# A change to a kernel

A Trainium2 kernel in raw Bass. Each change is traced through the code before it is run; then its result is given, and at the end why.

## The inputs

From the reference program:

~~~python
kernel_name = 'mk_macaron_d2_jaxref_r8_be6ae6'
~~~

The reference program's inputs, by name, type and shape:

~~~text
L0_attn_x: float32 [16, 512, 128]
L0_attn_WQ: float32 [128, 128]
L0_attn_WK: float32 [128, 128]
L0_attn_WV: float32 [128, 128]
L0_ffn_Wg: float32 [128, 8]
L0_ffn_bg: float32 [8]
L0_ffn_W1: float32 [8, 128, 512]
L0_ffn_b1: float32 [8, 512]
L0_ffn_W2: float32 [8, 512, 128]
L0_ffn_b2: float32 [8, 128]
L1_attn_W_in: float32 [512, 128]
L1_attn_conv_w1: float32 [256, 4]
L1_attn_conv_b1: float32 [256]
L1_attn_conv_w2: float32 [256, 4]
L1_attn_conv_b2: float32 [256]
L1_attn_conv_gates: float32 [2]
L1_attn_W_x: float32 [96, 256]
L1_attn_W_dt: float32 [256, 64]
L1_attn_b_dt: float32 [256]
L1_attn_A_log: float32 [256, 16]
L1_attn_D_param: float32 [256]
L1_attn_W_out: float32 [128, 256]
L1_ffn_gate_w: float32 [128, 8]
L1_ffn_w1: float32 [8, 128, 512]
L1_ffn_b1: float32 [8, 512]
L1_ffn_w2: float32 [8, 512, 128]
L1_ffn_b2: float32 [8, 128]
L1_ffn_gamma: float32 [128]
L1_ffn_beta: float32 [128]
~~~

## The kernel

This version passes the check below. Parts that the changes do not touch are left out, as marked.

~~~python
import concourse.bass as bass
from concourse import mybir
from contextlib import ExitStack
F32 = mybir.dt.float32
BF16 = mybir.dt.bfloat16
I32 = mybir.dt.int32
U32 = mybir.dt.uint32
ALU = mybir.AluOpType
ACT = mybir.ActivationFunctionType
AX = mybir.AxisListType
P = 128
BATCH, SEQ, D = 16, 512, 128
TOKENS = BATCH * SEQ
TILES = TOKENS // P
SEQ_TILES = SEQ // P
EXPERTS, TOPK, HIDDEN = 8, 2, 512
FT = HIDDEN // P
BLOCK = 256
# ... lines 19 to 25 stand in the diff
NOWHERE = TOPK * TOKENS
SPREAD = BLOCK // P
SIGN = EXPERTS
BASE = SIGN + TOPK * EXPERTS
MIDDLE = BASE + TOPK * EXPERTS
EIGHT = MIDDLE + EXPERTS
NUMBER = EIGHT + EXPERTS
SMALL = NUMBER + NBLK
PACK = HIDDEN + FT * D + FT
# ... lines 35 to 37 left out
INNER, STATES, RANK, TAPS = 256, 16, 64, 4
DT = INNER // P
PAD = 2 * (TAPS - 1)
class Chain:
    def __init__(self, eng, sem):
        self.eng, self.sem, self.n, self.base = eng, sem, 0, None
    def turn(self, i, per, turns):
        self.base, self.start, self.per, self.turns = i * per, self.n, per, turns
# ... lines 46 to 48 left out
        self.base = None
    def link(self, ins):
        ins.then_inc(self.sem, 1)
        self.n += 1
        at = self.n
        yield
        self.eng.wait_ge(self.sem, at if self.base is None else self.base + at)
# ... lines 56 to 58 left out
    for part in parts:
# ... lines 60 to 62 left out
    for part in parts:
        yield from part
def weave(*parts):
    parts = list(parts)
    while parts:
        for part in list(parts):
            if next(part, parts) is parts:
                parts.remove(part)
class Between:
    def __init__(self):
        self.parts = []
# ... lines 74 to 77 left out
    def end(self, part):
        if part in self.parts:
# ... lines 80 to 85 left out
        for part in list(self.parts):
# ... lines 87 to 99 left out
    def sb(self, n, shape, dtype=F32):
        return self.ctx.enter_context(self.nc.sbuf_tensor(f"{self.name}_{n}", shape, dtype))
# ... lines 102 to 115 left out
def sequences(eng, body, chain=None, links=0, steps=BATCH, tail=1):
    turns = (steps - 3 - tail) // 2
# ... lines 118 to 128 left out
class Norm:
    def __init__(self, st, k, name, double=False, tiles=SEQ_TILES, cut=None):
# ... lines 131 to 136 left out
    def dve_stats(self, nc, chain, s):
        chain.eng.sem_inc(self.begun, 1)
        t0, T = self.cut(s)
        st, m, o, v, w = self.stats[:, 0:T, :], self.mean[:, 0:T], self.odd[:, 0:T], self.var[:, 0:T], self.shifted[:, :, 0:T]
# ... lines 141 to 147 left out
        yield from chain.link(nc.vector.scalar_tensor_tensor(out=o, in0=o, scalar=0.25, in1=o, op0=ALU.mult, op1=ALU.mult))
        yield from chain.link(nc.vector.scalar_tensor_tensor(out=v, in0=v, scalar=1.0 / D, in1=o, op0=ALU.mult, op1=ALU.add))
# ... lines 150 to 163 left out
        yield from chain.link(nc.vector.scalar_tensor_tensor(out=newton, in0=root, scalar=-0.5, in1=root, op0=ALU.mult, op1=ALU.mult))
        yield from chain.link(nc.vector.tensor_tensor(newton, newton, shifted, ALU.mult))
        yield from chain.link(nc.vector.scalar_tensor_tensor(out=rstd, in0=newton, scalar=1.5, in1=root, op0=ALU.add, op1=ALU.mult))
# ... lines 167 to 175 left out
class Router:
    def __init__(self, st, k, first, psT, psL, psP, sizes=None, ring=False):
        self.k, self.first, self.psT, self.psL, self.psP = k, first, psT, psL, psP
        self.sizes, self.whole = sizes, sizes is not None and not ring
# ... lines 180 to 185 left out
        self.zeroed, self.tabled, self.counted = st.sem("r_zeroed"), st.sem("r_tabled"), st.sem("r_counted")
# ... lines 187 to 199 left out
    def rows(self, s, b):
        t0, T = self.cut(s)
        return self.xn[:, 0, t0:t0 + T, :] if self.whole else self.xn[:, b, 0:T, :]
# ... lines 203 to 207 left out
    def free(self, eng, b, turn):
        if self.sizes and not self.whole:
            if turn > 0:
                eng.wait_ge(self.scattered[b], self.sent(b, turn))
        elif not self.whole and not (isinstance(turn, int) and turn == 0):
            eng.wait_ge(self.scattered[b], turn * (TOPK * self.tiles * 16))
# ... lines 214 to 219 left out
    def act_rows_half(self, nc, act, s, b, h):
        if h == 0:
            self.free(act, b, s // 2)
        self.norm.act_apply(nc, act, self.rows(s, b), s, self.halves(s)[h]).then_inc(self.normed, 1)
# ... lines 224 to 253 left out
    def act_rows(self, nc, act, s, b, turn):
        self.free(act, b, turn)
        self.norm.act_apply(nc, act, self.rows(s, b), s).then_inc(self.normed, 1)
# ... lines 257 to 274 left out
    def act_1(self, nc, act, s, b):
# ... lines 276 to 279 left out
        else:
            nc.scalar.activation(self.xnT[:, 0:n], self.psT(b)[:, 0:n], ACT.Identity, scale=self.k.gamma[:, :], bias=self.k.beta[:, :]).then_inc(self.turned, 1)
# ... lines 282 to 285 left out
    def dve_2a(self, nc, dve, chain, s, b):
# ... lines 287 to 293 left out
        nc.vector.tensor_tensor(L, src, self.wide(top, T), ALU.subtract).then_inc(self.centred, 1)
# ... lines 295 to 298 left out
    def dve_2b(self, nc, dve, chain, s, b):
# ... lines 300 to 312 left out
        nc.vector.tensor_tensor(self.hot_bf[:, 0:T, :], hot, self.all4(k.small[:, SIGN:SIGN + TOPK * EXPERTS], T), ALU.mult).then_inc(self.chosen, 1)
# ... lines 314 to 317 left out
    def pe_2(self, nc, pe, s, b):
        psP, W, T = self.psP(b), TOPK * EXPERTS, self.cut(s)[1]
# ... lines 320 to 326 left out
    def dve_2c(self, nc, dve, chain, s, b):
        k, W, T = self.k, TOPK * EXPERTS, self.cut(s)[1]
        psP, pos, row = self.psP(b), self.pos[:, 0:T, :], self.row[:, 0:T, :]
        dve.wait_ge(self.placed, s + 1)
        yield from chain.link(nc.vector.tensor_tensor(pos, psP[:, 0:T * W].rearrange("p (t c) -> p t c", t=T), self.all4(self.run[:, :], T), ALU.add))
        nc.vector.tensor_tensor(self.run[:, :], psP[:, T * W:(T + 1) * W], self.run[:, :], ALU.add).then_inc(self.counted, 1)
        yield from chain.link(nc.vector.tensor_tensor(pos, pos, self.hot[:, 0:T, :], ALU.mult))
        yield from chain.link(nc.vector.tensor_reduce(row, pos.rearrange("p t (c e) -> p t c e", c=TOPK), AX.X, ALU.add))
        nc.vector.tensor_copy(self.ids(s, b), row.rearrange("p t c -> p (t c)")).then_inc(self.rowed, 1)
    def dve_start(self, nc):
        return nc.vector.tensor_copy(self.run[:, :], self.k.small[:, BASE:BASE + TOPK * EXPERTS])
    def links(self):
        return (3, 2, 11 + 2, 3) if self.first else (3 + 1, 1, 11 + 2, 3)
    def pool_start(self, pool):
        self.last_row = pool.to_reg(DUMP - 1)
# ... lines 342 to 344 left out
    def pool_one(self, pool, s, b, i):
        if i == 0:
            pool.wait_ge(self.rowed, s + 1)
            pool.sem_inc(self.taken, 1)
        pool.indirect_dma_start(out=self.k.xslots[:, :], out_offset=bass.IndirectOffsetOnAxis(ap=self.ids(s, b)[:, i:i + 1].bitcast(U32), axis=0),
# ... lines 350 to 369 stand in the diff
            chain(nc.vector.tensor_scalar(length[:, :], length[:, :], float(CAPACITY), None, ALU.min))
# ... lines 371 to 402 stand in the diff
        else:
            for b in range(2):
                sp.wait_ge(self.scattered[b], self.sent(b, len(self.sizes)) if self.sizes else TILES // 2 * TOPK * 16)
# ... lines 406 to 416 stand in the diff
def clear_rows(nc, rows):
    rows = rows.rearrange("p (r d) -> p r d", d=ROW)
    nc.vector.memset(rows[:, :, 0:D], 0.0)
    nc.vector.memset(rows[:, :, D + 1:], 0.0)
    return nc.vector.memset(rows[:, :, D:D + 1], float(NOWHERE))
class Take:
    def __init__(self, st, k, source, tiles=SEQ_TILES, cut=None):
# ... lines 424 to 426 left out
        self.store = st.sb("t_rows", [P, 2, tiles, TOPK * D])
    def load(self, eng, s):
        t0, T = self.cut(s)
        if s >= 2:
            eng.wait_ge(self.taken, s - 1)
        rows = self.source[t0 * TOPK * P:(t0 + T) * TOPK * P, :].rearrange("(t p c) d -> p t (c d)", p=P, c=TOPK)
        eng.dma_start(self.store[:, s % 2, 0:T, :], rows).then_inc(self.arrived[s % 2], 16)
# ... lines 434 to 442 left out
    def dve_sum(self, nc, dve, s, total):
        t0, T = self.cut(s)
        x = self.k.X[:, bass.ds(t0, T), :]
        dve.wait_ge(self.summed, s + 1)
        nc.vector.tensor_tensor(x, x, total[:, 0:T * D].rearrange("p (a d) -> p a d", a=T), ALU.add).then_inc(self.taken, 1)
        dve.wait_ge(self.taken, s + 1)
    def dve(self, nc, dve, chain, s, b, turn):
        t0, T = self.cut(s)
        x = self.k.X[:, bass.ds(t0, T), :]
        dve.wait_ge(self.arrived[b], turn * 16 + 16)
        for c in range(TOPK):
            yield from chain.link(nc.vector.tensor_tensor(x, x, self.store[:, b, 0:T, c * D:(c + 1) * D], ALU.add))
        dve.sem_inc(self.taken, 1)
STEPS = [SEQ_TILES, SEQ_TILES] + [2 * SEQ_TILES] * (TILES // SEQ_TILES // 2 - 1)
def route_stage(nc, k, name, source, first, x=None, here=(), blank=(), w=None):
    with Stage(nc, name) as st:
        st.sems.extend(here)
        psT, psL, psP = st.pb("psT", [P, 2 * SEQ_TILES * P]), st.pb("psL", [P, 2, BANK]), st.pb("psP", [P, BANK])
# ... lines 461 to 467 stand in the diff
        if w:
            tap, gmax = st.sb("tap", [P, 2, TAPS, INNER]), st.sb("gmax", [P, 1])
        last = len(STEPS) - 1
        block = st.block()
        @block.vector
        def _(dve):
# ... lines 474 to 476 left out
            clear_rows(nc, empty[:, :]).then_inc(cleared, 1)
# ... lines 478 to 495 left out
            if w:
# ... lines 497 to 503 left out
                nc.vector.tensor_scalar(k.gates[:, :], k.gates[:, :], gmax[:, :], None, ALU.subtract).then_inc(gated, 1)
# ... lines 505 to 549 left out
        def _(sp):
# ... lines 551 to 559 left out
            for y in blank:
                whole = y.rearrange("(p a r) d -> p a (r d)", p=P, r=BLOCK // D)
                sp.dma_start(whole, nothing[:, :].rearrange("p (a d) -> p a d", a=1).to_broadcast([P, NOWHERE * D // P // BLOCK, BLOCK])).then_inc(blanked, 16)
# ... lines 563 to 568 left out
def end_stage(nc, k, source, out):
    with Stage(nc, "end") as st:
        rows = st.sb("rows", [P, BATCH, SEQ_TILES, TOPK * D])
# ... lines 572 to 576 left out
        def _(sp):
            for s in range(BATCH):
                both = source[s * SEQ * TOPK:(s + 1) * SEQ * TOPK, :].rearrange("(t p c) d -> p t (c d)", p=P, c=TOPK)
                sp.dma_start(rows[:, s, :, :], both).then_inc(arrived[s], 16)
        @block.vector
        def _(dve):
            def add(s, c, signal):
                nc.vector.tensor_tensor(of(s), of(s), rows[:, s, :, c * D:(c + 1) * D], ALU.add).then_inc(signal, 1)
# ... lines 585 to 595 left out
def load_rows(eng, k, x, here, s):
    t0, T = sum(STEPS[:s]), STEPS[s]
    eng.dma_start(k.X[:, t0:t0 + T, :], x[t0 * P:(t0 + T) * P, :].rearrange("(t p) d -> p t d", p=P)).then_inc(here[s], 16)
def load_stage(nc, k, x, here, consts, l0_bg, gate_w, gamma, beta):
    with Stage(nc, "load") as st:
        loaded, zeroed, cleared = map(st.sem, ("loaded", "zeroed", "cleared"))
        empty = st.sb("empty", [P, SPREAD * ROW])
# ... lines 603 to 607 left out
        def _(pool):
            nc.gpsimd.iota(token_i[:, :], pattern=[[TOPK * P, TILES]], base=0, channel_multiplier=TOPK)
            nc.gpsimd.iota(slot_i[:, :], pattern=[[1, SPREAD]], base=0, channel_multiplier=SPREAD).then_inc(counted, 1)
        @block.sync
        def _(sp):
            wide = lambda v: v.rearrange("(a e) -> a e", a=1)
            for dst, src in ((raw[:, :], consts[:, P:4 * P]), (k.ident[:, :], consts[:, 0:P]), (k.small[:, :], consts[:, 36 * P:]),
                             (k.bg[:, :], wide(l0_bg).to_broadcast([P, EXPERTS])), (k.gamma[:, :], gamma.rearrange("(p a) -> p a", a=1)),
                             (k.beta[:, :], beta.rearrange("(p a) -> p a", a=1)), (k.gate_w[:, 0, :], gate_w[0]), (k.gate_w[:, 1, :], gate_w[1])):
# ... lines 617 to 621 left out
        def _(act):
            act.wait_ge(cleared, 1)
            act.dma_start(k.xslots[DUMP:DUMP + BLOCK, :].rearrange("(p r) d -> p (r d)", p=P), empty[:, :]).then_inc(zeroed, 16)
            act.wait_ge(zeroed, 16)
        @block.vector
        def _(dve):
            nc.vector.memset(k.ones[:, :], 1.0)
            clear_rows(nc, empty[:, :]).then_inc(cleared, 1)
# ... lines 630 to 636 stand in the diff
def blocks_stage(nc, k, name, pack, down_bias, gelu, target, affine=False):
    with Stage(nc, name) as st:
        sem, sb, pb = st.sem, st.sb, st.pb
        w_ready = [sem(f"w_ready{i}") for i in range(RING)]
        x_ready = [sem(f"x_ready{i}") for i in range(RING)]
        stored = [sem(f"stored{i}") for i in range(RING)]
        x_flipped, xT_ready, h_summed, h_ready, y_summed, y_biased, y_ready, weighed, g_ready, sent = map(
            sem, ("x_flipped", "xT_ready", "h_summed", "h_ready", "y_summed", "y_biased", "y_ready", "weighed", "g_ready", "sent"))
        W = sb("W", [P, RING, PACK])
        b2 = sb("b2", [P, RING, 1, D])
        xs = sb("xs", [P, RING, SPREAD, ROW])
        to_row = sb("to_row", [P, RING, SPREAD], I32)
        first_g, gate = sb("first_g", [P, 2, SPREAD]), sb("gate", [P, 2, SPREAD])
        xT = sb("xT", [P, 2, BLOCK])
        H = sb("H", [P, 2, FT, BLOCK])
        yr = sb("yr", [P, RING, SPREAD, D])
        psX = pb("psX", [P, BANK])
# ... lines 654 to 668 stand in the diff
            def load(j, q, waits):
                r = sp.value_load(k.block_row[0:1, bass.ds(j, 1)], min_val=0, max_val=DUMP)
                e = sp.value_load(k.owner[0:1, bass.ds(j, 1)], min_val=0, max_val=EXPERTS - 1)
# ... lines 672 to 678 stand in the diff
                sp.dma_start(b2[:, q, 0, :], down_bias[bass.ds(e, 1), :].to_broadcast([P, D])).then_inc(w_ready[q], 16)
            for q in range(RING):
                load(q, q, False)
# ... lines 682 to 706 stand in the diff
                b = q % 2
# ... lines 708 to 723 stand in the diff
        @block.scalar
        def _(act):
            def one(j, q):
# ... lines 727 to 765 stand in the diff
            meant(0, 0, 0)
            turns(dve, one)
def attention_stage(nc, k, wqkv, source):
    with Stage(nc, "att") as st:
        sem, sb, pb = st.sem, st.sb, st.pb
# ... lines 771 to 773 left out
            sem, ("scored", "topped", "exped", "p_flipped", "p_turned", "summed", "added", "holed", "cleared"))
        W = sb("W", [P, 3, P])
        xn = sb("xn", [P, 4, D])
        xnT = sb("xnT", [P, SEQ])
        QT, KT = sb("QT", [P, 2, SEQ]), sb("KT", [P, 2, SEQ])
# ... lines 779 to 785 stand in the diff
        psR = pb("psR", [P, SEQ])
        G = Take(st, k, source)
        groups = [[s] for s in range(2)] + [[s, s + 1] for s in range(2, BATCH, 2)]
        pairs = [[s, s + 1] for s in range(0, BATCH - 4, 2)] + [[s] for s in range(BATCH - 4, BATCH)]
        tiles_of = lambda lists: [len(one) * SEQ_TILES for one in lists]
        N = Norm(st, k, "n", tiles=2 * SEQ_TILES, cut=lambda g: (groups[g][0] * SEQ_TILES, len(groups[g]) * SEQ_TILES))
        R = Router(st, k, True, None, lambda b: psR[:, 0:8 * EXPERTS], lambda b: psR[:, 256:], tiles_of(pairs), ring=True)
        group_of = {s: g for g, one in enumerate(groups) for s in one}
        ends = {one[-1]: g for g, one in enumerate(pairs)}
# ... lines 795 to 800 left out
        def _(sp):
            sp.dma_start(W[:, :, :], wqkv).then_inc(w_ready, 16)
# ... lines 803 to 811 left out
        def _(pe):
# ... lines 813 to 820 left out
            def project_k(s):
                pe.wait_ge(turned, s + 1)
                nc.tensor.matmul(psT[:, :], W[:, 1, :], xnT[:, :], start=True, stop=True).then_inc(k_summed, 1)
            def project_q(s):
                if s > 0:
                    pe.wait_ge(v_ready, s)
                nc.tensor.matmul(psQ[:, :], W[:, 0, :], xnT[:, :], start=True, stop=True).then_inc(q_summed, 1)
# ... lines 828 to 925 left out
        def _(act):
# ... lines 927 to 952 left out
            def body(s, b):
                due, fresh = ends.get(s - 2), ends.get(s - 1)
                for i in range(ST):
# ... lines 956 to 959 left out
                    nc.scalar.activation(E[:, i % 2, 0:n], S[:, i % 2, 0:n], ACT.Exp, bias=ntop[:, i:i + 1], scale=SCALE,
                                         accum_out=total[:, i:i + 1]).then_inc(exped, 1)
# ... lines 962 to 1010 left out
        def _(dve):
            chain = Chain(dve, linked)
            clear_rows(nc, empty[:, :]).then_inc(cleared, 1)
# ... lines 1014 to 1097 left out
def scan_stage(nc, k, source):
    with Stage(nc, "ssm") as st:
        sem, sb, pb = st.sem, st.sb, st.pb
# ... lines 1101 to 1107 left out
        v, rest = sb("v", [P, DT, SEQ]), sb("rest", [P, DT, SEQ])
        RA, RH, RP = 4, 4, 4
        dA, H, HC = (sb(n, [P, r, DT, SEQ]) for n, r in (("dA", RA), ("H", RH), ("HC", RP)))
        ST, NB = SEQ_TILES, STATES
        SKIP = 10
# ... lines 1113 to 1119 stand in the diff
        G, N = Take(st, k, source), Norm(st, k, "n")
        R = Router(st, k, False, lambda b: psR[:, :], lambda b: psR[:, 0:4 * EXPERTS], lambda b: psR[:, 256:])
        linked, setup, closed, normed, flipped, turned, fronted, emptied, z_fronted, z_done, silu_done, mixes, mixed = map(
            sem, "linked setup closed normed flipped turned fronted emptied z_fronted z_done silu_done mixes mixed".split())
        projected, low_ready, one_ready, dt_summed, v_half, v_ready, abs_ready, u_ready, l_ready, rest_ready, sized, delta_ready, ux_ready = map(
            sem, "projected low_ready one_ready dt_summed v_half v_ready abs_ready u_ready l_ready rest_ready sized delta_ready ux_ready".split())
        dA_ready, dBx_half, dBx_done, h_half, h_ready, hc_ready, y_summed, y_ready, out_summed, added, cleared = map(
            sem, "dA_ready dBx_half dBx_done h_half h_ready hc_ready y_summed y_ready out_summed added cleared".split())
# ... lines 1128 to 1130 left out
        fronts = [psX[:, 0, :], psX[:, 1, :], ux[:, 0, :], ux[:, 1, :]], [psY[:, 0, :], psY[:, 1, :]]
        def at_least(eng, signal, count):
            if count > 0:
                eng.wait_ge(signal, count)
        @block.sync
        def _(sp):
            def spread(s, b):
# ... lines 1138 to 1141 left out
                for c in range(CHUNKS):
                    if s > 0 or c >= SLOTS:
                        sp.wait_ge(hc_ready, s * NB + (c - SLOTS + 1) * CHUNK)
                    sp.dma_start(BC[:, c % SLOTS, :, :, :], both[:, :, c * CHUNK:(c + 1) * CHUNK, :].to_broadcast([P, 2, CHUNK, SEQ])).then_inc(bc_ready[c % SLOTS], 16)
# ... lines 1146 to 1153 left out
        def _(pe):
# ... lines 1155 to 1211 left out
            def out(s, to=psR):
                pe.wait_ge(y_ready, s + 1)
# ... lines 1214 to 1223 left out
            def total(s, b, n):
# ... lines 1225 to 1262 left out
            for s in range(BATCH):
                b = s % 2
                before, after, later, older = there(s - 1), there(s + 1), there(s + 2), there(s - 2)
# ... lines 1266 to 1317 left out
        def _(act):
# ... lines 1319 to 1321 left out
            def empty(s, g, front):
# ... lines 1323 to 1397 left out
            for s in range(BATCH):
                b = s % 2
                before, after, later, older = there(s - 1), there(s + 1), there(s + 2), there(s - 2)
# ... lines 1401 to 1447 left out
        def _(pool):
            R.pool_start(pool)
            for s in range(BATCH):
                for n in range(NB if s < LAST else NB - 1):
                    pool.wait_ge(h_ready, s * NB + n + 1)
                    pool.wait_ge(dBx_done, s * NB + n + 2)
                    at_least(pool, y_summed, s * NB + n - RP + 1)
                    nc.gpsimd.tensor_tensor(HC[:, n % RP, :, :], H[:, n % RH, :, :], BC[:, n // CHUNK % SLOTS, 1, n % CHUNK:n % CHUNK + 1, :].to_broadcast([P, DT, SEQ]), ALU.mult).then_inc(hc_ready, 1)
# ... lines 1456 to 1461 left out
        def _(dve):
# ... lines 1463 to 1469 left out
            def correct(s):
                dve.wait_ge(one_ready, s + 1)
                nc.vector.scalar_tensor_tensor(out=rest[:, :, :], in0=rest[:, :, :], scalar=-1.0, in1=soft, op0=ALU.add, op1=ALU.subtract, reverse1=True).then_inc(rest_ready, 1)
# ... lines 1473 to 1483 left out
            def gated(s, b):
                dve.wait_ge(y_summed, s * NB + NB)
                dve.wait_ge(z_done, s * DT + DT)
                nc.vector.tensor_tensor(v[:, :, :], psY[:, :, :], zs[:, b, :, :], ALU.mult).then_inc(y_ready, 1)
            def close():
                for dt in range(DT):
                    dve.wait_ge(h_half if dt == 0 else h_ready, BATCH * NB)
                    at_least(dve, y_summed, BATCH * NB - RP)
                    nc.vector.tensor_tensor(HC[:, (NB - 1) % RP, dt, :], H[:, (NB - 1) % RH, dt, :], BC[:, (CHUNKS - 1) % SLOTS, 1, CHUNK - 1, :], ALU.mult).then_inc(closed, 1)
# ... lines 1493 to 1497 left out
            def state(s, n):
# ... lines 1499 to 1505 left out
                nc.vector.tensor_tensor(psX[:, 0, :], ux[:, 0, :], BC[:, c % SLOTS, 0, n % CHUNK, :], ALU.mult).then_inc(dBx_half, 1)
# ... lines 1507 to 1510 left out
                nc.vector.tensor_tensor(psX[:, 1, :], ux[:, 1, :], BC[:, c % SLOTS, 0, n % CHUNK, :], ALU.mult).then_inc(dBx_done, 1)
# ... lines 1512 to 1517 left out
                nc.vector.tensor_tensor_scan(H[:, n % RH, 0, :], dA[:, n % RA, 0, :], psX[:, 0, :], 0.0, ALU.mult, ALU.add).then_inc(h_half, 1)
                dve.wait_ge(dBx_done, m + 1)
                nc.vector.tensor_tensor_scan(H[:, n % RH, 1, :], dA[:, n % RA, 1, :], psX[:, 1, :], 0.0, ALU.mult, ALU.add).then_inc(h_ready, 1)
# ... lines 1521 to 1532 left out
            for s in range(BATCH):
                b = s % 2
                before, after, later, older = there(s - 1), there(s + 1), there(s + 2), there(s - 2)
# ... lines 1536 to 1566 left out
            clear_rows(nc, empty).then_inc(cleared, 1)
# ... lines 1568 to 1573 left out
def macaron_kernel(nc, x, consts, l0_pack, l1_pack, l0_b2, l1_b2, wqkv, l0_bg, l0_wg, l1_wg, gamma, beta, w_in, taps, w_x, w_dt, w_out, col, conv_gates, out):
    k = Core()
    with ExitStack() as ctx:
        sb = lambda n, s, t=F32: ctx.enter_context(nc.sbuf_tensor(n, s, t))
        k.X = sb("X", [P, TILES, D])
        k.ident = sb("ident", [P, P])
        k.ident_bf = sb("ident_bf", [P, P], BF16)
        k.before = sb("before", [P, P], BF16)
        k.causal = sb("causal", [P, P], BF16)
        k.ones = sb("ones", [P, P], BF16)
        k.small = sb("small", [P, SMALL])
        k.bg = sb("bg", [P, EXPERTS])
        k.gate_w = sb("gate_w", [P, 2, EXPERTS])
        k.gamma, k.beta = sb("gamma", [P, 1]), sb("beta", [P, 1])
# ... lines 1588 to 1593 stand in the diff
        k.mixer = sb("mixer", [P, 2, P])
        k.Wx, k.Wdt, k.Wout = sb("Wx", [P, DT, RANK + 2 * STATES]), sb("Wdt", [RANK, INNER]), sb("Wout", [P, DT, D])
        k.col, k.gates, k.A = sb("col", [P, DT, 4 + STATES]), sb("gates", [P, 2]), sb("A", [P, DT, STATES])
        k.bc_rows = nc.dram_tensor("bc_rows", [2, 2 * STATES, SEQ], F32, kind="Internal").ap()
        k.xslots = nc.dram_tensor("xslots", [DUMP + BLOCK, ROW], F32, kind="Internal").ap()
        back = {n: nc.dram_tensor(f"{n}_back", [NOWHERE, D], F32, kind="Internal").ap() for n in "abcd"}
        here = [nc.alloc_semaphore(f"x_here{i}") for i in range(len(STEPS))]
        load_stage(nc, k, x, here, consts, l0_bg, (l0_wg, l1_wg), gamma, beta)
# ... lines 1602 to 1611 left out
def kernel(**inputs):
# ... lines 1613 to 1628 left out
    middle = e * REGION + TOKENS
    consts[:, 36 * P:] = np.concatenate([EXPERTS - e, np.repeat([-1, 1], EXPERTS), middle - 1, middle, middle, e, np.arange(NBLK)])
    two = lambda v: v.reshape(DT, P, -1).transpose(1, 0, 2)
    rows = lambda n: a[f"L1_attn_{n}"].reshape(INNER, -1)
# ... lines 1633 to 1656 left out
~~~

## The check

Each version is built for the chip and then run in the instruction-level simulator with its race detector on. The run must end, and the outputs must be finite and agree with the reference within bounds. A version can fail by a data race, a semaphore race, a deadlock, NaN or inf, wrong values, a read of memory that it has not written, or a refusal by the build. The simulator fills memory that was never written with NaN and refuses most reads of bytes that still belong to an earlier tile. The race detector takes semaphore waits and drains, with what follows from them, as order. Queue order serves between TensorE's matmuls and transposes, except in the row-tile case below; on another engine it does not order a compute instruction's write after an earlier compute instruction's read, whatever the distance. It also counts as data races, when nothing orders them, two engines on one PSUM bank and 32-partition quadrant, reads included; two matmuls from different row tiles of one tiling mode into one bank and quadrant; and two Pool instructions in which different Q7 cores both read or both write the same 16 partitions, the cores being counted from each operand's start partition. A wait on an engine's compute instruction covers its earlier compute instructions. Most reads of SBUF or PSUM bytes last written under another tensor's name are refused, padding included.

## Change 1, to the kernel above

~~~diff
--- before.py
+++ after.py
@@ -19,7 +19,10 @@
 BANK = 512
 RING = 4
 CAPACITY = -(-12 * TOKENS * TOPK // (10 * EXPERTS))
-NBLK = TOKENS * TOPK // BLOCK + EXPERTS - 1
+HALF = BLOCK // 2
+BIGS, SMALLS = TOKENS * TOPK // BLOCK, EXPERTS - 1
+NBLK = BIGS + SMALLS
+EDGES = EXPERTS + 1
 REGION = 2 * TOKENS + BLOCK
 DUMP = EXPERTS * REGION
 ROW = D + 1 + TOPK
@@ -350,20 +353,29 @@
                                 in_=self.rows(s, b)[:, i // 2, :], in_offset=None, bounds_check=self.last_row, oob_is_err=False).then_inc(self.scattered[0 if self.whole else b], 16)
     def dve_tables(self, nc, dve, chain, st):
         k, E = self.k, EXPERTS
-        names = "n1 start length nblk end before ones".split()
-        n1, start, length, nblk, end, before, ones = (st.sb(f"r_{n}", [P, E]) for n in names)
-        count_i = st.sb("r_count_i", [P, E], I32)
-        owner, late = (st.sb(f"r_{n}", [P, NBLK, E]) for n in ("owner", "late"))
-        of_block, row_f = st.sb("r_of_block", [P, NBLK]), st.sb("r_row_f", [P, NBLK])
+        n1, start, length = (st.sb(f"r_{n}", [P, E]) for n in ("n1", "start", "length"))
+        halves_i, bigs_i = st.sb("r_halves_i", [P, E], I32), st.sb("r_bigs_i", [P, E], I32)
+        units, upto, onward = (st.sb(f"r_{n}", [P, 2, E]) for n in ("units", "upto", "onward"))
+        edge, row_step = st.sb("r_edge", [P, 2, EDGES]), st.sb("r_row_step", [P, 2, EDGES])
+        base = st.sb("r_base", [P, 2, E + 2])
+        reached, part = (st.sb(f"r_{n}", [P, NBLK, 2, EDGES]) for n in ("reached", "part"))
+        odd_place, in_big, row_f, owner_f = (st.sb(f"r_{n}", [P, NBLK]) for n in ("odd_place", "in_big", "row_f", "owner_f"))
+        excess = st.sb("r_excess", [P, 1])
         middle = k.small[:, MIDDLE:MIDDLE + E]
-        per_block = lambda v: v.rearrange("p (a e) -> p a e", a=1).to_broadcast([P, NBLK, E])
-        number = k.small[:, NUMBER:NUMBER + NBLK]
-        numbers = number.rearrange("p (n a) -> p n a", a=1).to_broadcast([P, NBLK, E])
         counts = st.sb("r_counts", [P, TOPK * E])
         first_n, second_n = counts[:, 0:E], counts[:, E:2 * E]
+        per_block = lambda v: v.rearrange("p (a e) -> p a e", a=1).to_broadcast([P, NBLK, EDGES])
+        per_edge = lambda v: v.rearrange("p (n a) -> p n a", a=1).to_broadcast([P, NBLK, EDGES])
+        all_blocks = lambda v: v.rearrange("p g e -> p (g e)").rearrange("p (a c) -> p a c", a=1).to_broadcast([P, NBLK, 2 * EDGES])
+        flat = lambda v: v.rearrange("p n g e -> p n (g e)")
+        nc.vector.memset(onward[:, 0, :], 1.0)
+        nc.vector.memset(onward[:, 1, 0:1], 0.0)
+        nc.vector.memset(onward[:, 1, 1:], 1.0)
+        nc.vector.memset(edge[:, :, 0:1], 0.0)
+        nc.vector.memset(base[:, :, 0:1], 0.0)
+        nc.vector.memset(base[:, :, E + 1:], 0.0)
         chain(nc.vector.tensor_tensor(counts[:, :], self.run[:, :], k.small[:, BASE:BASE + TOPK * E], ALU.subtract))
         chain(nc.vector.tensor_tensor(counts[:, :], counts[:, :], k.small[:, SIGN:SIGN + TOPK * E], ALU.mult))
-        chain(nc.vector.memset(ones[:, :], 1.0))
         chain(nc.vector.tensor_tensor(length[:, :], first_n, second_n, ALU.add))
         if self.first:
             chain(nc.vector.tensor_scalar(n1[:, :], first_n, float(CAPACITY), None, ALU.min))
@@ -371,32 +383,39 @@
         else:
             chain(nc.vector.tensor_copy(n1[:, :], first_n))
         chain(nc.vector.tensor_tensor(start[:, :], middle, n1[:, :], ALU.subtract))
-        chain(nc.vector.tensor_tensor(nblk[:, :], start[:, :], length[:, :], ALU.add))
-        nc.vector.tensor_copy(k.pad_row[:, :], nblk[:, :]).then_inc(self.tabled, 1)
-        chain(nc.vector.tensor_scalar(length[:, :], length[:, :], float(BLOCK - 1), None, ALU.add))
-        chain(nc.vector.tensor_copy(count_i[:, :], length[:, :]))
-        chain(nc.vector.tensor_scalar(count_i[:, :], count_i[:, :], BLOCK.bit_length() - 1, None, ALU.arith_shift_right))
-        chain(nc.vector.tensor_copy(nblk[:, :], count_i[:, :]))
-        chain(nc.vector.tensor_tensor_scan(end[:, :], ones[:, :], nblk[:, :], 0.0, ALU.mult, ALU.add))
-        chain(nc.vector.tensor_tensor(before[:, :], end[:, :], nblk[:, :], ALU.subtract))
-        chain(nc.vector.tensor_tensor(owner[:, :, :], per_block(before[:, :]), numbers, ALU.is_le))
-        chain(nc.vector.tensor_tensor(late[:, :, :], per_block(end[:, :]), numbers, ALU.is_gt))
-        chain(nc.vector.tensor_tensor(owner[:, :, :], owner[:, :, :], late[:, :, :], ALU.mult))
-        chain(nc.vector.tensor_reduce(of_block[:, :], owner[:, :, :], AX.X, ALU.add))
-        chain(nc.vector.tensor_scalar(before[:, :], before[:, :], float(-BLOCK), float(-DUMP), ALU.mult, ALU.add))
-        chain(nc.vector.tensor_tensor(start[:, :], start[:, :], before[:, :], ALU.add))
-        chain(nc.vector.tensor_tensor(late[:, :, :], owner[:, :, :], per_block(start[:, :]), ALU.mult))
-        chain(nc.vector.tensor_reduce(row_f[:, :], late[:, :, :], AX.X, ALU.add))
-        chain(nc.vector.tensor_tensor(of_block[:, :], of_block[:, :], number, ALU.mult))
-        chain(nc.vector.tensor_scalar(of_block[:, :], of_block[:, :], float(BLOCK), float(DUMP), ALU.mult, ALU.add))
-        chain(nc.vector.tensor_tensor(row_f[:, :], row_f[:, :], of_block[:, :], ALU.add))
-        chain(nc.vector.tensor_copy(k.block_row[:, :], row_f[:, :]))
-        chain(nc.vector.tensor_tensor(late[:, :, :], owner[:, :, :], per_block(middle), ALU.mult))
-        chain(nc.vector.tensor_reduce(of_block[:, :], late[:, :, :], AX.X, ALU.add))
-        chain(nc.vector.tensor_tensor(k.middle[:, :], of_block[:, :], row_f[:, :], ALU.subtract))
-        chain(nc.vector.tensor_tensor(late[:, :, :], owner[:, :, :], per_block(k.small[:, EIGHT:EIGHT + E]), ALU.mult))
-        chain(nc.vector.tensor_reduce(of_block[:, :], late[:, :, :], AX.X, ALU.add))
-        nc.vector.tensor_copy(k.owner[:, :], of_block[:, :])
+        nc.vector.tensor_tensor(k.pad_row[:, :], start[:, :], length[:, :], ALU.add).then_inc(self.tabled, 1)
+        chain(nc.vector.tensor_scalar(halves_i[:, :], length[:, :], float(HALF - 1), None, ALU.add))
+        chain(nc.vector.tensor_scalar(halves_i[:, :], halves_i[:, :], HALF.bit_length() - 1, None, ALU.arith_shift_right))
+        chain(nc.vector.tensor_scalar(bigs_i[:, :], halves_i[:, :], 1, None, ALU.arith_shift_right))
+        chain(nc.vector.tensor_copy(units[:, 0, :], bigs_i[:, :]))
+        chain(nc.vector.tensor_scalar(units[:, 0, :], units[:, 0, :], 2.0, None, ALU.mult))
+        chain(nc.vector.tensor_tensor(units[:, 1, :], halves_i[:, :], units[:, 0, :], ALU.subtract))
+        chain(nc.vector.tensor_scalar(units[:, 1, :], units[:, 1, :], 2.0, None, ALU.mult))
+        whole = lambda v: v.rearrange("p g e -> p (g e)")
+        chain(nc.vector.tensor_tensor_scan(whole(upto[:, :, :]), whole(onward[:, :, :]), whole(units[:, :, :]), 0.0, ALU.mult, ALU.add))
+        chain(nc.vector.tensor_copy(edge[:, :, 1:], upto[:, :, :]))
+        total = upto[:, 0, E - 1:E]
+        nc.vector.tensor_scalar(excess[:, :], total, float(-2 * BIGS), 0.0, ALU.add, ALU.max)
+        chain(nc.vector.tensor_scalar(odd_place[:, :], k.twice[:, :], total, None, ALU.subtract))
+        nc.vector.tensor_scalar(in_big[:, :], k.place[:, :], total, float(HALF), ALU.is_lt, ALU.mult)
+        chain(nc.vector.tensor_scalar(odd_place[:, BIGS:], odd_place[:, BIGS:], excess[:, :], None, ALU.subtract))
+        nc.vector.tensor_tensor(reached[:, :, 0, :], per_block(edge[:, 0, :]), per_edge(k.place[:, :]), ALU.is_le)
+        chain(nc.vector.tensor_tensor(reached[:, :, 1, :], per_block(edge[:, 1, :]), per_edge(odd_place[:, :]), ALU.is_le))
+        nc.vector.scalar_tensor_tensor(out=base[:, 0, 1:E + 1], in0=edge[:, 0, 0:E], scalar=float(-HALF), in1=start[:, :], op0=ALU.mult, op1=ALU.add)
+        chain(nc.vector.scalar_tensor_tensor(out=base[:, 1, 1:E + 1], in0=units[:, 0, :], scalar=float(HALF), in1=start[:, :], op0=ALU.mult, op1=ALU.add))
+        chain(nc.vector.tensor_scalar(base[:, :, 1:E + 1], base[:, :, 1:E + 1], float(-DUMP), None, ALU.add))
+        chain(nc.vector.tensor_tensor(row_step[:, :, :], base[:, :, 1:], base[:, :, 0:E + 1], ALU.subtract))
+        chain(nc.vector.tensor_tensor(flat(part[:, :, :, :]), flat(reached[:, :, :, :]), all_blocks(row_step[:, :, :]), ALU.mult))
+        chain(nc.vector.tensor_reduce(row_f[:, :], flat(part[:, :, :, :]), AX.X, ALU.add))
+        chain(nc.vector.tensor_tensor(in_big[:, :], in_big[:, :], k.place[:, :], ALU.mult))
+        chain(nc.vector.scalar_tensor_tensor(out=row_f[:, :], in0=in_big[:, :], scalar=float(DUMP), in1=row_f[:, :], op0=ALU.add, op1=ALU.add))
+        nc.vector.tensor_copy(k.block_row[:, :], row_f[:, :])
+        chain(nc.vector.tensor_tensor(flat(part[:, :, :, :]), flat(reached[:, :, :, :]), all_blocks(k.owner_step[:, :, :]), ALU.mult))
+        chain(nc.vector.tensor_reduce(owner_f[:, :], flat(part[:, :, :, :]), AX.X, ALU.add))
+        nc.vector.tensor_copy(k.owner[:, :], owner_f[:, :])
+        chain(nc.vector.tensor_scalar(owner_f[:, :], owner_f[:, :], float(REGION), float(TOKENS), ALU.mult, ALU.add))
+        chain(nc.vector.tensor_tensor(k.middle[:, :], owner_f[:, :], row_f[:, :], ALU.subtract))
+        chain(nc.vector.tensor_scalar(k.middle[:, BIGS:], k.middle[:, BIGS:], 2.0, None, ALU.mult))
     def sp_landed(self, sp):
         if self.whole:
             sp.wait_ge(self.scattered[0], TILES * TOPK * 16)
@@ -406,11 +425,11 @@
     def sp_pads(self, nc, sp, empty, cleared):
         sp.wait_ge(self.tabled, 1)
         sp.wait_ge(cleared, 1)
-        at = [sp.value_load(self.k.pad_row[0:1, e:e + 1], min_val=0, max_val=DUMP - BLOCK) for e in range(EXPERTS)]
+        at = [sp.value_load(self.k.pad_row[0:1, e:e + 1], min_val=0, max_val=DUMP - HALF) for e in range(EXPERTS)]
         if self.first:
             self.sp_landed(sp)
         for r in at:
-            sp.dma_start(self.k.xslots[bass.ds(r, BLOCK), :].rearrange("(p r) d -> p (r d)", p=P), empty).then_inc(self.zeroed, 16)
+            sp.dma_start(self.k.xslots[bass.ds(r, HALF), :], empty).then_inc(self.zeroed, 16)
         if not self.first:
             self.sp_landed(sp)
         sp.wait_ge(self.zeroed, EXPERTS * 16)
@@ -461,7 +480,7 @@
         R = Router(st, k, first, lambda b: psT[:, :], lambda b: psL[:, b % 2, :], lambda b: psP[:, :], STEPS)
         G = Take(st, k, source, max(STEPS), R.cut) if source is not None else None
         psG = st.pb("psG", [P, 2 * SEQ_TILES * D]) if G else None
-        empty = st.sb("empty", [P, SPREAD * ROW])
+        empty = st.sb("empty", [P, ROW])
         blanked, linked, cleared, loaded, gated, exped = map(st.sem, ("blanked", "linked", "cleared", "loaded", "gated", "exped"))
         if blank:
             nothing = st.sb("nothing", [P, BLOCK])
@@ -630,7 +649,14 @@
             dve.wait_ge(counted, 1)
             nc.vector.tensor_copy(k.token[:, :], token_i[:, :])
             nc.vector.tensor_copy(k.slot[:, :], slot_i[:, :])
+            nc.vector.memset(k.owner_step[:, :, 0:1], 0.0)
+            nc.vector.memset(k.owner_step[:, :, 1:EXPERTS], 1.0)
+            nc.vector.memset(k.owner_step[:, :, EXPERTS:], float(1 - EXPERTS))
             dve.wait_ge(loaded, 8 * 16)
+            number = k.small[:, NUMBER:NUMBER + NBLK]
+            nc.vector.tensor_scalar(k.twice[:, :], number, 2.0, None, ALU.mult)
+            nc.vector.tensor_scalar(k.place[:, 0:BIGS], number[:, 0:BIGS], 2.0, None, ALU.mult)
+            nc.vector.tensor_scalar(k.place[:, BIGS:], number[:, BIGS:], float(BIGS), None, ALU.add)
             nc.vector.tensor_copy(k.before[:, :], raw[:, 0:P])
             nc.vector.tensor_copy(k.causal[:, :], raw[:, P:2 * P])
             nc.vector.tensor_copy(k.ident_bf[:, :], raw[:, 2 * P:3 * P])
@@ -654,15 +680,18 @@
         psH = pb("psH", [P, FT, BANK])
         psY = pb("psY", [P, 2, BANK])
         block = st.block()
-        TURNS, REST = NBLK // RING, NBLK % RING
+        TURNS = BIGS // RING
+        parts = lambda j: 1 if isinstance(j, int) and j >= BIGS else SPREAD
+        rows = lambda j: parts(j) * P
+        scatters = lambda q, turns: SPREAD * min(turns, TURNS) + max(turns - TURNS, 0)
         def turns(eng, one):
             for q in range(RING):
                 one(q, q, 0)
-            with eng.Fori(1, TURNS) as t:
+            with eng.Fori(1, TURNS - 1) as t:
                 for q in range(RING):
                     one(t * RING + q, q, t)
-            for q in range(REST):
-                one(TURNS * RING + q, q, TURNS)
+            for j in range(BIGS - RING, NBLK):
+                one(j, j % RING, j // RING)
         final = lambda j: isinstance(j, int) and j == NBLK - 1
         @block.sync
         def _(sp):
@@ -672,7 +701,7 @@
                 if waits:
                     sp.wait_ge(x_flipped, j - RING + 1)
                     sp.wait_ge(g_ready, j - RING + 1)
-                sp.dma_start(xs[:, q, :, :], k.xslots[bass.ds(r, BLOCK), :].rearrange("(p s) d -> p s d", p=P)).then_inc(x_ready[q], 16)
+                sp.dma_start(xs[:, q, 0:parts(j), :], k.xslots[bass.ds(r, rows(j)), :].rearrange("(p s) d -> p s d", p=P)).then_inc(x_ready[q], 16)
                 if waits:
                     sp.wait_ge(y_ready, j - RING + 1)
                 sp.dma_start(W[:, q, :], pack[bass.ds(e, 1), :, :].rearrange("a p n -> (a p) n")).then_inc(w_ready[q], 16)
@@ -682,25 +711,25 @@
             with sp.Fori(1, TURNS) as t:
                 for q in range(RING):
                     load(t * RING + q, q, True)
-            for q in range(REST):
-                load(TURNS * RING + q, q, True)
+            for j in range(BIGS, NBLK):
+                load(j, j % RING, True)
         @block.gpsimd
         def _(pool):
             last_row = pool.to_reg(NOWHERE - 1)
             def one(j, q, t):
                 pool.wait_ge(y_ready, j + 1)
                 pool.sem_inc(sent, 1)
-                for s in range(SPREAD):
+                for s in range(parts(j)):
                     pool.indirect_dma_start(out=target[:, :], out_offset=bass.IndirectOffsetOnAxis(ap=to_row[:, q, s:s + 1].bitcast(U32), axis=0),
                                             in_=yr[:, q, s, :], in_offset=None, bounds_check=last_row, oob_is_err=False).then_inc(stored[q], 16)
             turns(pool, one)
             for q in range(RING):
-                pool.wait_ge(stored[q], (TURNS + (q < REST)) * SPREAD * 16)
+                pool.wait_ge(stored[q], scatters(q, (NBLK - q + RING - 1) // RING) * 16)
         @block.tensor
         def _(pe):
             def flip_in(j, q, t):
                 pe.wait_ge(x_ready[q], t * 16 + 16)
-                for s in range(SPREAD):
+                for s in range(parts(j)):
                     last = nc.tensor.transpose(psX[:, s * P:(s + 1) * P], xs[:, q, s, 0:D], k.ident[:, :])
                 last.then_inc(x_flipped, 1)
             def one(j, q, t):
@@ -708,16 +737,16 @@
                 pe.wait_ge(w_ready[q], t * 32 + 32)
                 pe.wait_ge(xT_ready, j + 1)
                 for f in range(FT):
-                    nc.tensor.matmul(psH[:, f, 0:BLOCK], W[:, q, f * P:(f + 1) * P], xT[:, b, :], start=True, stop=True).then_inc(h_summed, 1)
+                    nc.tensor.matmul(psH[:, f, 0:rows(j)], W[:, q, f * P:(f + 1) * P], xT[:, b, 0:rows(j)], start=True, stop=True).then_inc(h_summed, 1)
                 if not final(j):
                     flip_in(j + 1, (q + 1) % RING, t + (q + 1) // RING)
                 if not (isinstance(j, int) and j < 2):
                     pe.wait_ge(y_ready, j - 1)
                 for f in range(FT):
                     pe.wait_ge(h_ready, j * FT + f + 1)
-                    for s in range(SPREAD):
+                    for s in range(parts(j)):
                         last = nc.tensor.matmul(psY[:, b, s * D:(s + 1) * D], H[:, b, f, s * P:(s + 1) * P], W[:, q, HIDDEN + f * D:HIDDEN + (f + 1) * D],
-                                                start=(f == 0 and s == 0), stop=(f == FT - 1 and s == SPREAD - 1))
+                                                start=(f == 0 and s == 0), stop=(f == FT - 1 and s == parts(j) - 1))
                 last.then_inc(y_summed, 1)
             flip_in(0, 0, 0)
             turns(pe, one)
@@ -727,39 +756,40 @@
                 b = q % 2
                 for f in range(FT):
                     act.wait_ge(h_summed, j * FT + f + 1)
-                    nc.scalar.activation(H[:, b, f, :], psH[:, f, 0:BLOCK], gelu, bias=W[:, q, HIDDEN + FT * D + f:HIDDEN + FT * D + f + 1]).then_inc(h_ready, 1)
+                    nc.scalar.activation(H[:, b, f, 0:rows(j)], psH[:, f, 0:rows(j)], gelu, bias=W[:, q, HIDDEN + FT * D + f:HIDDEN + FT * D + f + 1]).then_inc(h_ready, 1)
             with act.Fori(0, TURNS) as t:
                 for q in range(RING):
                     one(t * RING + q, q)
-            for q in range(REST):
-                one(TURNS * RING + q, q)
+            for j in range(BIGS, NBLK):
+                one(j, j % RING)
         @block.vector
         def _(dve):
             def turn_in(j, q):
                 dve.wait_ge(x_flipped, j + 1)
-                b, rows = q % 2, psX[:, 0:BLOCK]
+                b, n = q % 2, rows(j)
                 if affine:
-                    nc.vector.tensor_scalar(xT[:, b, :], rows, k.gamma[:, :], k.beta[:, :], ALU.mult, ALU.add).then_inc(xT_ready, 1)
+                    nc.vector.tensor_scalar(xT[:, b, 0:n], psX[:, 0:n], k.gamma[:, :], k.beta[:, :], ALU.mult, ALU.add).then_inc(xT_ready, 1)
                 else:
-                    nc.vector.tensor_copy(xT[:, b, :], rows).then_inc(xT_ready, 1)
+                    nc.vector.tensor_copy(xT[:, b, 0:n], psX[:, 0:n]).then_inc(xT_ready, 1)
             def meant(j, q, t):
                 if not (isinstance(t, int) and t == 0):
-                    dve.wait_ge(stored[q], t * SPREAD * 16)
-                b, middle = q % 2, k.middle[:, bass.ds(j, 1)]
-                nc.vector.scalar_tensor_tensor(out=to_row[:, q, :], in0=k.slot[:, :], scalar=middle, in1=xs[:, q, :, D], op0=ALU.is_ge, op1=ALU.add)
-                nc.vector.scalar_tensor_tensor(out=first_g[:, b, :], in0=k.slot[:, :], scalar=middle, in1=xs[:, q, :, D + 1], op0=ALU.is_lt, op1=ALU.mult)
-                nc.vector.scalar_tensor_tensor(out=gate[:, b, :], in0=k.slot[:, :], scalar=middle, in1=xs[:, q, :, D + 2], op0=ALU.is_ge, op1=ALU.mult).then_inc(weighed, 1)
+                    dve.wait_ge(stored[q], scatters(q, t) * 16 if isinstance(t, int) else t * SPREAD * 16)
+                b, n, middle = q % 2, parts(j), k.middle[:, bass.ds(j, 1)]
+                slot = k.slot[:, 0:n]
+                nc.vector.scalar_tensor_tensor(out=to_row[:, q, 0:n], in0=slot, scalar=middle, in1=xs[:, q, 0:n, D], op0=ALU.is_ge, op1=ALU.add)
+                nc.vector.scalar_tensor_tensor(out=first_g[:, b, 0:n], in0=slot, scalar=middle, in1=xs[:, q, 0:n, D + 1], op0=ALU.is_lt, op1=ALU.mult)
+                nc.vector.scalar_tensor_tensor(out=gate[:, b, 0:n], in0=slot, scalar=middle, in1=xs[:, q, 0:n, D + 2], op0=ALU.is_ge, op1=ALU.mult).then_inc(weighed, 1)
                 dve.wait_ge(weighed, j + 1)
-                nc.vector.tensor_tensor(gate[:, b, :], gate[:, b, :], first_g[:, b, :], ALU.add).then_inc(g_ready, 1)
+                nc.vector.tensor_tensor(gate[:, b, 0:n], gate[:, b, 0:n], first_g[:, b, 0:n], ALU.add).then_inc(g_ready, 1)
             def one(j, q, t):
-                b = q % 2
+                b, n = q % 2, parts(j)
                 if not final(j):
                     turn_in(j + 1, (q + 1) % RING)
                 dve.wait_ge(y_summed, j + 1)
-                nc.vector.tensor_tensor(yr[:, q, :, :], psY[:, b, 0:SPREAD * D].rearrange("p (s d) -> p s d", s=SPREAD), b2[:, q, :, :].to_broadcast([P, SPREAD, D]), ALU.add).then_inc(y_biased, 1)
+                nc.vector.tensor_tensor(yr[:, q, 0:n, :], psY[:, b, 0:n * D].rearrange("p (s d) -> p s d", s=n), b2[:, q, :, :].to_broadcast([P, n, D]), ALU.add).then_inc(y_biased, 1)
                 dve.wait_ge(y_biased, j + 1)
                 dve.wait_ge(g_ready, j + 1)
-                nc.vector.tensor_tensor(yr[:, q, :, :], yr[:, q, :, :], gate[:, b, :].rearrange("p (s a) -> p s a", a=1).to_broadcast([P, SPREAD, D]), ALU.mult).then_inc(y_ready, 1)
+                nc.vector.tensor_tensor(yr[:, q, 0:n, :], yr[:, q, 0:n, :], gate[:, b, 0:n].rearrange("p (s a) -> p s a", a=1).to_broadcast([P, n, D]), ALU.mult).then_inc(y_ready, 1)
                 if not final(j):
                     meant(j + 1, (q + 1) % RING, t + (q + 1) // RING)
             turn_in(0, 0)
@@ -779,7 +809,7 @@
         V = sb("V", [P, 2, 4, D])
         hole, S, E, PT = (sb(n, [P, 2, SEQ]) for n in ("hole", "S", "E", "PT"))
         top, ntop, total, inv = (sb(n, [P, SEQ_TILES]) for n in ("top", "ntop", "total", "inv"))
-        empty = sb("empty", [P, SPREAD * ROW])
+        empty = sb("empty", [P, ROW])
         psT = pb("psT", [P, SEQ])
         psQ, psO = pb("psQ", [P, SEQ]), pb("psO", [P, D])
         psS, psE = pb("psS", [P, 2, SEQ]), pb("psE", [P, 2, SEQ])
@@ -1113,7 +1143,7 @@
         CHUNK, SLOTS = 2, 4
         CHUNKS = STATES // CHUNK
         BC = sb("BC", [P, SLOTS, 2, CHUNK, SEQ])
-        empty = dA[:, 0, :, :].rearrange("p a t -> p (a t)")[:, 0:SPREAD * ROW]
+        empty = dA[:, 0, :, :].rearrange("p a t -> p (a t)")[:, 0:ROW]
         psA, psX, ux = pb("psA", [P, SEQ]), pb("psX", [P, DT, SEQ]), pb("ux", [P, DT, SEQ])
         psR, psY = pb("psR", [P, SEQ]), pb("psY", [P, DT, SEQ])
         bc_ready, rows_out = [sem(f"bc_ready{i}") for i in range(SLOTS)], sem("rows_out")
@@ -1588,6 +1618,8 @@
         k.token, k.slot = sb("token", [P, TILES]), sb("slot", [P, SPREAD])
         k.pad_row = sb("pad_row", [P, EXPERTS], I32)
         k.middle = sb("middle", [P, NBLK])
+        k.place, k.twice = sb("place", [P, NBLK]), sb("twice", [P, NBLK])
+        k.owner_step = sb("owner_step", [P, 2, EDGES])
         k.block_row = sb("block_row", [P, NBLK], I32)
         k.owner = sb("owner", [P, NBLK], I32)
         k.Win, k.Wtap, k.diag = sb("Win", [P, 2 * INNER]), sb("Wtap", [P, 2, TAPS, INNER]), sb("diag", [P, DT, P])
~~~

### Trace

1. The diff, hunk by hunk.
 - Constants: HALF=128, BIGS=16384/256=64, SMALLS=7, NBLK=71 (unchanged), EDGES=9.
 - `dve_tables`: new SBUF scratch (halves_i, bigs_i, units, upto, onward, edge, row_step, base, reached, part, odd_place, in_big, owner_f, excess). It refills `k.pad_row`, `k.block_row`, `k.owner`, `k.middle`.
 - `sp_pads`: each pad shrinks from 256 to 128 rows. `empty` shrinks to [P, ROW] in route, att and ssm.
 - `load_stage`: fills `k.owner_step`, `k.twice`, `k.place`.
 - `blocks_stage`: blocks 64..70 handle 128 rows, so loop ends, widths and `stored` counts change.
 - Kernel: new `place`, `twice`, `owner_step`.

2. Loops in `blocks_stage`. TURNS=16. `turns` runs j=0..3, then `Fori(1, TURNS - 1)` gives t=1..14, which is j=4..59, then j=60..70 as Python ints. The old `Fori(1, TURNS)` followed by `TURNS * RING` shows that the upper bound is exclusive. Every j occurs once, and `parts(j)` is 2 for loop values, which are all below 64. At j=63, `turn_in(64)` and `flip_in(64)` see an int and use 128 rows.

3. `stored`. At q=0 the blocks are 0,4,..,60 and 64,68, so 16*2+2=34 scatters. `scatters(0, (71+3)//4=18)` is 32+2=34. At q=3, `scatters(3, 17)`=33, and 67 is the one small block there. In `meant(68,0,17)` the wait is 33*16, after block 64. Counts agree.

4. Operands of small blocks. `psY[:, b, 0:n*D]` with n=1 is written by the matmul with s=0 and stopped by `s == parts(j) - 1`. H, psH and xT are cut to `rows(j)` by writer and reader alike. Nothing wider than was written is read.

5. Table arithmetic. The scan runs over 16 flat columns, and `onward[:, 1, 0:1]`=0 restarts the second half. For a big block at place 2j, `reached[:, :, 0, :]` picks base[e+1] = start - 128*edge - DUMP, and `in_big * place` adds 128*place, giving start+128*(place-edge). Past the end base[9]=0, so the row is DUMP. With total=130, excess=2, and j=66 gives 132-130-2=0, the first odd half. Slots needed: halves are at most 135, and B=64 with 7 odd gives 71. The numbers fit.

6. Are the initial memsets ordered before their use? They carry no increment, but the chained `counts` subtract after them increments and is waited for, and a wait on an engine's compute instruction covers its earlier compute instructions. `excess` is followed by the chained `odd_place`, whose wait covers it before the `odd_place[:, BIGS:]` subtract. `base[:, 0, ...]` and `reached[:, :, 0, :]` are covered by the following chained instruction each. `in_big` is covered likewise.

7. How does `chain(...)` order things? Its argument is built, hence issued, before the call. `link` then does `ins.then_inc(self.sem, 1)` and waits after it. The exact wrapper passed to `dve_tables` lies in left-out lines, but no wrapper can place a wait ahead of an instruction already issued as its argument. So a bare `nc.vector...` followed by `chain(nc.vector...)` has no wait between the two.

8. Five bare instructions are therefore tested against their next neighbour's writes.
 - `k.pad_row` reads start and length; the next writes halves_i. No overlap.
 - `excess` reads total; the next writes odd_place.
 - `in_big` reads k.place and total; the next writes odd_place.
 - `nc.vector.tensor_copy(k.block_row[:, :], row_f[:, :])` reads row_f; the next writes part, and row_f is never rewritten.
 - `nc.vector.tensor_copy(k.owner[:, :], owner_f[:, :])` reads owner_f; the next is `chain(nc.vector.tensor_scalar(owner_f[:, :], owner_f[:, :], float(REGION), float(TOKENS), ALU.mult, ALU.add))`, which writes all 71 columns of owner_f in place.

9. Does anything order that last pair? The wait after the `tensor_reduce` into owner_f precedes both. The copy has no `then_inc`, and the tensor_scalar's wait comes after its write. Both are VectorE instructions. The Trainium skill's VectorE page says that the pipeline DRAIN is a start-to-start gap and not a data-visibility fence, which gives no cover to claim. Under the check's terms, queue order on any engine except TensorE does not order a write after an earlier read, at any distance. This is a write-after-read on the same bytes with nothing between: a data race.

10. Did the earlier code contain the same pattern? It read `of_block` into `k.owner` as the very last instruction, with no later write. Its bare copy of nblk to `k.pad_row` was followed by three chained instructions before nblk was rewritten. So the passing `dve_tables` avoids the pattern, and the hazard is new there. It lies in straight-line code of every routing.

11. A second place: pad length. For B<64 an odd half sits in a big slot, which loads 256 rows from start+(h-1)*128. Pads reach start+length+128, which is below start+(h+1)*128 unless length is a multiple of 128. The rows between are never written on the first routing, and may be stale later. With H=131 halves and 5 odd experts, B=63 and this happens; with H=132 and 4 odd, B=64 and it does not. It depends on the drawn counts.

12. `sp_pads` shapes: `xslots[ds(r, HALF), :]` is [128, ROW] and `empty` is [128, ROW]. `load_stage` keeps its 256-row `empty` for the dump. `k.place` and `k.twice` are written after `loaded` covers `k.small`. These close.

13. Weighing. The write-after-read on owner_f is in `dve_tables`, runs in the first routing whatever the data, and comes before any block load. The short pads could bring NaN, unwritten reads or wrong rows, but only for some counts and later. The forecast is a data race on owner_f between the copy to `k.owner` and the in-place scaling.

Verdict before the run: it fails with a data race (chance of passing: 7 in 100).

### Result

The version produced NaN or inf.

~~~text
NonfiniteError: xslots has 7991 nan elements, 23.828125%
~~~

## Trying a fix

Step 11 found this. The 33536 elements of `xslots` are 256 rows of 131; 7991 are 61 rows, so 67 real rows plus a 128-row pad leave 61 unwritten. Pads must reach BLOCK rows. Step 9's unordered `owner_f` read is mended too.

~~~diff
--- before.py
+++ after.py
@@ -413,5 +413,5 @@
         chain(nc.vector.tensor_tensor(flat(part[:, :, :, :]), flat(reached[:, :, :, :]), all_blocks(k.owner_step[:, :, :]), ALU.mult))
         chain(nc.vector.tensor_reduce(owner_f[:, :], flat(part[:, :, :, :]), AX.X, ALU.add))
-        nc.vector.tensor_copy(k.owner[:, :], owner_f[:, :])
+        chain(nc.vector.tensor_copy(k.owner[:, :], owner_f[:, :]))
         chain(nc.vector.tensor_scalar(owner_f[:, :], owner_f[:, :], float(REGION), float(TOKENS), ALU.mult, ALU.add))
         chain(nc.vector.tensor_tensor(k.middle[:, :], owner_f[:, :], row_f[:, :], ALU.subtract))
@@ -426,9 +426,10 @@
         sp.wait_ge(self.tabled, 1)
         sp.wait_ge(cleared, 1)
-        at = [sp.value_load(self.k.pad_row[0:1, e:e + 1], min_val=0, max_val=DUMP - HALF) for e in range(EXPERTS)]
+        at = [sp.value_load(self.k.pad_row[0:1, e:e + 1], min_val=0, max_val=DUMP - BLOCK) for e in range(EXPERTS)]
+        pads = empty[:, :].rearrange("p (a d) -> p a d", a=1).to_broadcast([P, SPREAD, ROW])
         if self.first:
             self.sp_landed(sp)
         for r in at:
-            sp.dma_start(self.k.xslots[bass.ds(r, HALF), :], empty).then_inc(self.zeroed, 16)
+            sp.dma_start(self.k.xslots[bass.ds(r, BLOCK), :].rearrange("(p s) d -> p s d", p=P), pads).then_inc(self.zeroed, 16)
         if not self.first:
             self.sp_landed(sp)
~~~

Any block starts before its expert's last row, so 256 pad rows cover the rest of a 256-row load. REGION keeps BLOCK spare rows for them. One DMA per expert leaves the `zeroed` count alone, and the small `empty` is broadcast as `nothing` already is. The chained copy orders the read of `owner_f` before its rewrite. The remaining risks are the broadcast's lowering, a chain count fixed in left-out lines and a fault in the new loops that the NaN hid. Chance of passing: 85 in 100.

The patched version passed the check.

The pass agrees with the arithmetic on the pads: no owned block's load now runs past its expert's last cleared row, a cure, though the patched version was not run on a chip. It gives up the shorter pads and keeps the small `empty`. "Any block starts before its expert's last row" is too strong: where the last half holds one row, the block starts at that row, and 256 pad rows still cover its load. The sentence also leaves out dump blocks, which have no expert; `load_stage` clears theirs. The chained copy to `k.owner` adds order that no run tested alone or showed to be needed.

## Why change 1 failed

The rule follows from the two slot sizes: a pad must reach as far as the largest load that can start in an expert's last half. Before the change each load and each pad covered `BLOCK` rows, so the end was always cleared.

A chip would be harmed: column `D` of each loaded row becomes `to_row`, so rows holding old routing data can scatter wrong values into valid rows of `target`.

The trace in hindsight. Step 11 had the right place and bound. Step 13 ranked it below the race as happening "only for some counts and later", though step 11's own examples, B=63 and B=64, put the boundary at ordinary counts. No bound in the code keeps the big blocks at 64 or more, and several routings each draw their own counts.

Steps 9 and 13 forecast a data race between the copy to `k.owner` and the in-place scaling of `owner_f`. The first run went through `dve_tables` before any block load and reported NaN, no race. So the forecast of that message is refuted, and the race itself stays unshown. Step 5's "The numbers fit" counted slots, not the rows that each slot loads.

To carry over. When a change shrinks padding to a smaller block but lets a small remainder fall into a slot that still loads the large block, compare the last loaded row with the last cleared row for that case.
